# A change to a kernel

A Trainium2 kernel in raw Bass. Each change is traced through the code before it is run; then its result is given, and at the end why.

## The inputs

From the reference program:

~~~python
kernel_name = 'mk_xattn_ffn_d2_seqx_r8_65f710'
~~~

The reference program's inputs, by name, type and shape:

~~~text
x: float32 [64, 128, 128]
ctx_1024: float32 [64, 77, 128]
L0_xattn_Wq: float32 [128, 128]
L0_xattn_bq: float32 [128]
L0_xattn_Wk: float32 [128, 128]
L0_xattn_bk: float32 [128]
L0_xattn_Wv: float32 [128, 128]
L0_xattn_bv: float32 [128]
L0_xattn_Wo: float32 [128, 128]
L0_xattn_bo: float32 [128]
L0_ffn_norm1_w: float32 [128]
L0_ffn_norm2_w: float32 [128]
L0_ffn_Wq: float32 [128, 128]
L0_ffn_Wdkv: float32 [64, 128]
L0_ffn_Wuk: float32 [128, 64]
L0_ffn_Wuv: float32 [128, 64]
L0_ffn_Wo: float32 [128, 128]
L0_ffn_ln_g: float32 [64]
L0_ffn_ln_b: float32 [64]
L0_ffn_gate_w: float32 [4, 128]
L0_ffn_gate_b: float32 [4]
L0_ffn_W1: float32 [4, 512, 128]
L0_ffn_b1: float32 [4, 512]
L0_ffn_W2: float32 [4, 128, 512]
L0_ffn_b2: float32 [4, 128]
L1_xattn_Wq: float32 [128, 512]
L1_xattn_Wk: float32 [128, 512]
L1_xattn_Wv: float32 [128, 512]
L1_xattn_Wo: float32 [512, 128]
L1_xattn_bo: float32 [128]
L1_ffn_router_w: float32 [8, 128]
L1_ffn_expert_w1: float32 [8, 512, 128]
L1_ffn_expert_w2: float32 [8, 128, 512]
~~~

## The kernel

This version passes the check below. Parts that the changes do not touch are left out, as marked.

~~~python
import numpy as np
from contextlib import ExitStack
import concourse.bass as bass
from concourse import mybir
F32 = mybir.dt.float32
F16 = mybir.dt.float16
BF16 = mybir.dt.bfloat16
U16 = mybir.dt.uint16
ALU = mybir.AluOpType
ACT = mybir.ActivationFunctionType
AX = mybir.AxisListType
P = 128
D = 128
NB = 64
KC = 77
GB = 4
NG = NB // GB
TG = GB * P
H = 16
HD = D // H
HQ = 4
WH_ = 8
# ... lines 23 to 26 left out
FC = FF // P
# ... lines 28 to 30 left out
SPLIT_COLS = [
    ("ctx", NB * KC),
    ("a_q", D), ("a_k", D), ("a_v", D), ("a_o", D), ("a_bo", D),
    ("m_q", D), ("m_qs", D), ("m_kv", LAT), ("m_k", D), ("m_ks", D), ("m_v", D), ("m_o", D),
    ("w_q", WHID), ("w_k", WHID), ("w_v", WHID), ("w_o", WHID), ("w_bo", D),
    ("gate", E0), ("gate_b", E0), ("router", E1), ("b2", E0 * D),
# ... lines 37 to 48 left out
def lin(g, mult, add=0):
    i, c = g
    return mult * c + add if i is None else i * (2 * mult) + (mult * c + add)
# ... lines 52 to 55 left out
def wait(engine, semaphore, value):
    if isinstance(value, int) and value <= 0:
        return
    engine.wait_ge(semaphore, value)
# ... lines 60 to 69 left out
class Parts:
    def __init__(self, hi, lo):
        self.hi, self.lo = hi, lo
    def of(self, name, start, width, rows=P):
        a = OFF[name] + start
        return self.hi[:rows, bass.ds(a, width)], self.lo[:rows, bass.ds(a, width)]
def product(pe, out, left, right, first=True, last=True, check=True):
    (lh, ll), (rh, rl) = left, right
    kw = {} if check else {"skip_group_check": True}
    pe.matmul(out, lh, rh, start=first, stop=False, **kw)
    pe.matmul(out, lh, rl, start=False, stop=False, **kw)
    return pe.matmul(out, ll, rh, start=False, stop=last, **kw)
def split_columns(nc, src, n_cols, hi, lo):
    n = n_cols // CH
    with ExitStack() as ctx:
# ... lines 85 to 95 left out
        def _(act):
            for c in range(n):
                act.wait_ge(loaded[c % 2], 16 * (c // 2 + 1))
                act.activation(hi[:, c * CH:(c + 1) * CH], stage[:, c % 2, :], ACT.Copy).then_inc(hi_done, 1)
# ... lines 100 to 112 left out
def narrow_attention(nc, c, X, Y, latent):
    W, SM = c["parts"], c["small"]
# ... lines 115 to 118 left out
    with ExitStack() as ctx:
        def sb(name, shape, dt):
            return ctx.enter_context(nc.sbuf_tensor(f"{tag}_{name}", shape, dt))
# ... lines 122 to 125 left out
        Qd = sb("Qd", [P, 2, HQ, HQ, TG], F16)
        Ks = sb("Ks", [P, 2, HQ, GB * NK], F16)
        qh, ql = sb("qh", [P, TG], F16), sb("ql", [P, TG], F16)
        kh, kl = sb("kh", [P, GB * NK], F16), sb("kl", [P, GB * NK], F16)
# ... lines 130 to 132 left out
        xn = sb("xn", [P, GB, D], F32)
        xh, xl = sb("xh", [P, TG], F16), sb("xl", [P, TG], F16)
        mx = sb("mx", [P, H], F32)
        ng = sb("ng", [P, H], F16)
        mT = sb("mT", [P, 2, P], F16)
# ... lines 138 to 140 left out
        On = sb("On", [P, D], F32)
        oh, ol = sb("oh", [P, P], F16), sb("ol", [P, P], F16)
        if latent:
            sq, ms = sb("sq", [P, D], F32), sb("ms", [P, GB], F32)
# ... lines 145 to 150 left out
            lh, ll = sb("lh", [LAT, TG], F16), sb("ll", [LAT, TG], F16)
        pM = pb("pM", [P, H // 2, P])
        pS = pb("pS", [P, H // 2, P])
        pV = pb("pV", [P, HQ, P])
        pO = pb("pO", [P, 512])
        pP = pb("pP", [P, 512])
        pT = pb("pT", [P, 512])
        pTh = pT[:, 0:P // 2].bitcast(F16)
# ... lines 159 to 169 left out
        oh_done, ol_done, wo_ready, res_done = sem("oh_done"), sem("ol_done"), sem("wo_ready"), sem("res_done")
# ... lines 171 to 186 left out
        def slot(b, half, g, nxt, nxt2):
# ... lines 188 to 190 left out
            return (what, shift(g, 1), 1) if what and nxt else (None, None, 0)
# ... lines 192 to 194 left out
        def walk(engine, begin, step, finish):
            begin()
            groups(engine, lambda g, p, nxt, nxt2: [step(g, p, b, nxt, nxt2) for b in range(GB)])
# ... lines 198 to 204 left out
        def _(pe):
            pe.wait_ge(zeroed, 8)
            def project(what, g, p):
# ... lines 208 to 213 left out
                elif what in ("q", "qs"):
                    wait(pe, evac, use(g, "x") + 1)
                    mm = product(pe, pP[:, :TG], W.of(f"{tag}_{what}", 0, D), (xh[:], xl[:]))
                elif what in ("k", "ks") and not latent:
                    mm = product(pe, pP[:, :GB * KC], W.of("a_k", 0, D), W.of("ctx", lin(g, GB * KC), GB * KC))
                elif what in ("k", "ks"):
                    pe.wait_ge(lat_lo, lin(g, 1, 1))
                    mm = product(pe, pP[:, :TG], W.of(f"m_{what}", 0, D, LAT), (lh[:], ll[:]))
                elif what == "v":
                    for b in range(GB):
                        if latent:
                            s = slice(b * P, (b + 1) * P)
                            mm = product(pe, pP[:, s], (lh[:, s], ll[:, s]), W.of("m_v", 0, D, LAT))
                        else:
                            mm = product(pe, pP[:KC, b * P:(b + 1) * P], W.of("ctx", lin(g, GB * KC, b * KC), KC),
                                         W.of("a_v", 0, D))
                elif what == "lat":
                    wait(pe, evac, use(g, "x") + 1)
                    for b in range(GB):
                        s = slice(b * P, (b + 1) * P)
                        mm = product(pe, pP[:, b * LAT:(b + 1) * LAT], (xh[:, s], xl[:, s]), W.of("m_kv", 0, LAT))
# ... lines 235 to 257 left out
            def scores(g, p, b, half):
                wait(pe, exp_done, lin(g, 2 * GB, 2 * b + half))
                if half == 0:
                    pe.wait_ge(mt_kept, lin(g, GB, b + 1))
                for gg in range(2):
                    hg = 2 * half + gg
                    pe.matmul(pS[:NK, 4 * gg:4 * gg + 4, :], Ks[:, p, hg, b * NK:(b + 1) * NK],
                              Qd[:, p, hg, :, b * P:(b + 1) * P], start=True, stop=False, skip_group_check=True)
                    if latent:
                        pe.matmul(pS[:, 4 * gg:4 * gg + 4, :], c["id16"][:].bitcast(BF16), c["maskS"][:].bitcast(BF16), start=False, stop=False,
                                  skip_group_check=True)
                    for j in range(HQ):
                        mm = pe.matmul(pS[:NK, 4 * gg + j, :], c["sel"][:, HQ * hg + j, :NK], mT[:, b % 2, :],
                                       start=False, stop=(j == HQ - 1), skip_group_check=True)
                mm.then_inc(s_ready, 1)
            def values(g, p, b):
# ... lines 274 to 277 left out
                for hg in range(HQ):
                    for j in range(HQ):
                        h = HQ * hg + j
                        mm = pe.matmul(pV[32 * j:32 * j + HD + 1, hg, :], V[:NK, p, b, h, :], PT[:NK, b % 2, h, :],
                                       start=True, stop=True)
                mm.then_inc(pv_ready, 1)
            def turn_heads(g, b):
                pe.wait_ge(os_kept, lin(g, GB, b + 1))
                wait(pe, res_done, lin(g, GB, b))
# ... lines 287 to 289 left out
            def turn_output(g, b):
                pe.wait_ge(on_done, lin(g, GB, b + 1))
                pe.transpose(pO[:, :P], On[:], c["ident"][:]).then_inc(t2_ready, 1)
            def project_output(g, b):
                pe.wait_ge(oh_done, lin(g, GB, b + 1))
                pe.wait_ge(ol_done, lin(g, GB, b + 1))
                if latent:
                    mm = product(pe, pO[:, :D], (oh[:], ol[:]), W.of("m_o", 0, D))
                else:
                    product(pe, pO[:, :D], (oh[:], ol[:]), W.of("a_o", 0, D), last=False)
                    bh, bl = W.of("a_bo", 0, D)
                    pe.matmul(pO[:, :D], c["row0"][:], bh, start=False, stop=False)
                    mm = pe.matmul(pO[:, :D], c["row0"][:], bl, start=False, stop=True)
                mm.then_inc(wo_ready, 1)
# ... lines 304 to 308 left out
            def step(g, p, b, nxt, nxt2):
                gn, pn, bn = (g, p, b + 1) if b < GB - 1 else (shift(g, 1), 1 - p, 0)
                gp, pp, bp = (g, p, b - 1) if b else (shift(g, -1), 1 - p, GB - 1)
                more = nxt or b < GB - 1
                before = b > 0 or not is_first(g)
                max_transpose(g, p, b)
                what, gw, far = slot(b, 0, g, nxt, nxt2)
# ... lines 316 to 321 left out
                scores(g, p, b, 0)
# ... lines 323 to 326 left out
                what, gw, far = slot(b, 1, g, nxt, nxt2)
                if what:
                    project(what, gw, None)
                if before:
                    turn_output(gp, bp)
                scores(g, p, b, 1)
                if before:
                    project_output(gp, bp)
            def finish():
# ... lines 336 to 338 left out
                turn_output(g, GB - 1)
                project_output(g, GB - 1)
            walk(pe, begin, step, finish)
        @block.scalar
        def _(act):
            def part(what, g):
                u = use(g, what)
                if what == "x":
                    act.wait_ge(used, u + 1)
                    if latent:
                        act.activation(xh[:], pP[:, :TG], ACT.Copy, scale=SM("n1")).then_inc(hi_made, 1)
                    else:
                        act.activation(xh[:], pP[:, :TG], ACT.Copy).then_inc(hi_made, 1)
# ... lines 352 to 356 left out
                elif what in ("qs", "ks"):
# ... lines 358 to 360 left out
                    act.activation(dst[:], t1[:], ACT.Copy).then_inc(hi_made, 1)
                elif what == "latT":
                    act.wait_ge(evac, u + 1)
                    act.activation(lh[:], lt[:], ACT.Copy).then_inc(hi_made, 1)
# ... lines 365 to 377 left out
            def keep_heads(g, b):
                act.wait_ge(pv_ready, lin(g, GB, b + 1))
                wait(act, t1_ready, lin(g, GB, b))
                act.activation(Os[:], pV[:], ACT.Copy).then_inc(os_kept, 1)
            def output_hi(g, b):
                act.wait_ge(t2_ready, lin(g, GB, b + 1))
                wait(act, wo_ready, lin(g, GB, b))
                if latent:
                    act.activation(oh[:], pO[:, :P], ACT.Copy).then_inc(oh_done, 1)
                else:
                    act.activation(oh[:], pO[:, :P], ACT.Identity, bias=SM("bv")).then_inc(oh_done, 1)
# ... lines 389 to 396 left out
            def step(g, p, b, nxt, nxt2):
                gp, pp, bp = (g, p, b - 1) if b else (shift(g, -1), 1 - p, GB - 1)
                before = b > 0 or not is_first(g)
                what, gw, far = slot(b, 0, g, nxt, nxt2)
# ... lines 401 to 407 left out
                what, gw, far = slot(b, 1, g, nxt, nxt2)
                if what:
                    part(what, gw)
                if before:
                    output_hi(gp, bp)
                exps(g, p, b, 1)
            def finish():
                g = (None, NG - 1)
                keep_heads(g, GB - 1)
                output_hi(g, GB - 1)
            walk(act, begin, step, finish)
        @block.vector
        def _(dve):
# ... lines 421 to 519 left out
            def output_lo(g, b):
                dve.wait_ge(oh_done, lin(g, GB, b + 1))
                if latent:
                    dve.tensor_tensor(ol[:], pO[:, :P], oh[:], ALU.subtract).then_inc(ol_done, 1)
                else:
                    dve.scalar_tensor_tensor(ol[:], pO[:, :P], SM("bv"), oh[:], ALU.add,
                                             ALU.subtract).then_inc(ol_done, 1)
            def residual(g, b):
                n = bass.ds(lin(g, GB, b), 1)
                dve.wait_ge(wo_ready, lin(g, GB, b + 1))
                R = Y if latent else X
                dve.tensor_tensor(R[:, n, :], pO[:, :D].rearrange("p (o d) -> p o d", o=1), R[:, n, :],
                                  ALU.add).then_inc(res_done, 1)
            def begin():
# ... lines 534 to 538 left out
                dve.memset(pV[:], 0.0).then_inc(zeroed, 1)
# ... lines 540 to 552 left out
            def step(g, p, b, nxt, nxt2):
                gn, pn, bn = (g, p, b + 1) if b < GB - 1 else (shift(g, 1), 1 - p, 0)
                gp, pp, bp = (g, p, b - 1) if b else (shift(g, -1), 1 - p, GB - 1)
                more = nxt or b < GB - 1
# ... lines 557 to 560 left out
                what, gw, far = slot(b, 0, g, nxt, nxt2)
# ... lines 562 to 574 left out
                what, gw, far = slot(b, 1, g, nxt, nxt2)
                if what:
                    part(what, gw, (p + far) % 2)
                if before:
                    output_lo(gp, bp)
                    residual(gp, bp)
            def finish():
                g = (None, NG - 1)
                divide(g, GB - 1)
                output_lo(g, GB - 1)
                residual(g, GB - 1)
            walk(dve, begin, step, finish)
        @block.gpsimd
        def _(pool):
# ... lines 589 to 603 left out
            def squares(g):
                root(g, lambda: pool.wait_ge(sq_done, lin(g, GB, GB)), own_count(g, "squares"), ms[:], rr[:],
                     1.0 / D, RMS_EPS, rv[:], ms_done)
# ... lines 607 to 624 left out
                    latents(g)
            def begin():
                if not latent:
                    rows((None, 0))
                    rows((None, 1))
                    return
                for what, k in start:
                    if what == "x":
                        rows((None, k))
                        squares((None, k))
                    rope(what, (None, k))
            def step(g, p, b, nxt, nxt2):
                if b == 0 and nxt2:
                    rows(shift(g, 2))
                if not latent:
                    return
                if b == 1 and nxt2:
                    squares(shift(g, 2))
                for half_ in (0, 1):
                    what, gw, far = slot(b, half_, g, nxt, nxt2)
                    if what:
                        rope(what, gw)
            walk(pool, begin, step, lambda: None)
        @block.sync
        def _(sp):
            sp.wait_ge(zeroed, 8)
            def stack(g, p, what):
                if what == "q":
                    sp.wait_ge(rope_lo, lin(g, 2, 1)) if latent else sp.wait_ge(evac, use(g, "q") + 1)
                else:
                    sp.wait_ge(rope_lo, lin(g, 2, 2)) if latent else sp.wait_ge(evac, use(g, "k") + 1)
                settle(sp, c)
                wait(sp, s_ready, lin(g, 2 * GB, -2 * GB))
                settle(sp, c)
                for j in range(HQ):
                    for r in range(3):
                        if what == "q":
                            src = (qh, qh, ql)[r]
                            dst = Qd[32 * j + HD * r:32 * j + HD * (r + 1), p, :, j, :]
                        else:
                            src = (kh, kl, kh)[r]
                            dst = Ks[32 * j + HD * r:32 * j + HD * (r + 1), p, :, :]
                        sp.dma_start(dst, src[32 * j:32 * j + 32, :]).then_inc(q_sent if what == "q" else k_sent, 16)
            def begin():
                stack((None, 0), 0, "q")
                stack((None, 0), 0, "k")
            def step(g, p, b, nxt, nxt2):
                if b == 0 and nxt:
                    stack(shift(g, 1), 1 - p, "q")
                    stack(shift(g, 1), 1 - p, "k")
            walk(sp, begin, step, lambda: None)
    if latent:
        add_rows(nc, X, Y)
def add_rows(nc, X, Y):
    with nc.semaphore("rows_added") as added, nc.Block() as block:
        @block.vector
        def _(dve):
            for n in range(0, NB, 8):
                last = dve.tensor_tensor(X[:, n:n + 8, :], X[:, n:n + 8, :], Y[:, n:n + 8, :], ALU.add)
            last.then_inc(added, 1)
            dve.wait_ge(added, 1)
def wide_attention(nc, c, X):
    W = c["parts"]
    HB = WH_ // 2
    with ExitStack() as ctx:
        def sb(name, shape, dt):
            return ctx.enter_context(nc.sbuf_tensor(f"w_{name}", shape, dt))
        def pb(name, shape, dt=F32):
            return ctx.enter_context(nc.psum_tensor(f"w_{name}", shape, dt))
        def sem(name):
            return ctx.enter_context(nc.semaphore(f"w_{name}"))
        stats, aggr = sb("stats", [P, GB, 6], F32), sb("aggr", [P, GB, 2], F32)
        var, rstd = sb("var", [P, GB], F32), sb("rstd", [P, GB], F32)
        xn = sb("xn", [P, GB, D], F32)
        xh, xl = sb("xh", [P, TG], F16), sb("xl", [P, TG], F16)
        Qh, Ql = sb("Qh", [P, 2, HB, TG], F16), sb("Ql", [P, 2, HB, TG], F16)
        Kh, Kl = sb("Kh", [P, 2, HB, 2, GB * KC], F16), sb("Kl", [P, 2, HB, 2, GB * KC], F16)
        V = sb("V", [P, 2, WH_, WD + 1], F32)
        mx = sb("mx", [P, WH_], F32)
        ng = sb("ng", [P, WH_], F16)
# ... lines 705 to 711 stand in the diff
        heads_out = pV[:, :, :HB * (WD + 1)].rearrange("p b (h d) -> p b h d", d=WD + 1)
        pP = pb("pP", [P, 512])
        pT = pb("pT", [P, 512])
        zeroed, x_norm, ln_st, ln_agg, ln_rstd = (sem("zeroed"), sem("x_norm"), sem("ln_st"), sem("ln_agg"),
                                                  sem("ln_rstd"))
        own, used, hi_made, evac = sem("own"), sem("used"), sem("hi_made"), sem("evac")
        v_kept = sem("v_kept")
        m_ready, m_max, neg, mt_ready, mt_kept = (sem("m_ready"), sem("m_max"), sem("neg"), sem("mt_ready"),
                                                  sem("mt_kept"))
        s_ready, exp_done, pv_ready, rec_done, o_done = (sem("s_ready"), sem("exp_done"), sem("pv_ready"),
                                                         sem("rec_done"), sem("o_done"))
        o_turned = sem("o_turned")
        oh_done, ol_done, wo_ready, res_done = sem("oh_done"), sem("ol_done"), sem("wo_ready"), sem("res_done")
        block = ctx.enter_context(nc.Block())
        LEAD, USES = 2 + 2 * HB, 3 * GB + 1
        def use(g, what, b=0):
            if is_start(g, what):
                return {"x": 0 if g[1] == 0 else LEAD - 1, "q": 1 + 2 * b, "k": 2 + 2 * b}[what]
            if what == "x":
                return lin(g, USES, LEAD - 2 * USES + 3 * GB)
            if what == "v":
                if g[0] is None and g[1] == NG - 1:
                    return LEAD + USES * (NG - 1) - 1 + b
                return lin(g, USES, LEAD + 3 * b + 2)
            return lin(g, USES, LEAD - USES + 3 * b + (what == "k"))
        def is_start(g, what):
            return g[0] is None and (what == "x" and g[1] < 2 or what in "qk" and g[1] == 0)
        def values_before(g, what, b):
            if is_start(g, what):
                return 0
            if what == "x":
                return lin(g, GB, -GB)
            return lin(g, GB, b) if what == "v" else lin(g, GB, b - GB)
        def by_vector(g, what, b=0):
            if is_start(g, what):
                return use(g, what, b) + 1
            if what == "x":
                return lin(g, 2 * GB + 1, LEAD - 2 * (2 * GB + 1) + 2 * GB + 1)
            if what == "v":
                if g[0] is None and g[1] == NG - 1:
                    return LEAD + (2 * GB + 1) * (NG - 1) - 1
                return lin(g, 2 * GB + 1, LEAD + 2 * b + 2)
            return lin(g, 2 * GB + 1, LEAD - (2 * GB + 1) + 2 * b + (what == "k") + 1)
        def earlier(g, b, by):
            if b >= by:
                return g, b - by
            return None if is_first(g) else (shift(g, -1), b - by + GB)
        def walk(engine, begin, step, finish):
            begin()
            groups(engine, lambda g, p, nxt, nxt2: [step(g, p, b, nxt, nxt2) for b in range(GB)])
            finish()
        start = [("x", 0, 0)] + [(w, 0, b) for b in range(HB) for w in "qk"] + [("x", 1, 0)]
        @block.tensor
        def _(pe):
            pe.wait_ge(zeroed, 4)
            def project(what, g, b):
                wait(pe, evac, by_vector(g, what, b) - (what != "v"))
                wait(pe, v_kept, values_before(g, what, b))
                if what == "x":
                    pe.wait_ge(x_norm, lin(g, GB, GB))
                    for t in range(GB):
                        mm = pe.transpose(pP[:, t * P:(t + 1) * P], xn[:, t, :], c["ident"][:])
                elif what == "q":
                    wait(pe, evac, by_vector(g, "x"))
                    mm = product(pe, pP[:, :TG], W.of("w_q", b * P, P), (xh[:], xl[:]))
                elif what == "k":
                    mm = product(pe, pP[:, :GB * KC], W.of("w_k", b * P, P), W.of("ctx", lin(g, GB * KC), GB * KC))
                else:
                    mm = product(pe, pP[:KC, :], W.of("ctx", lin(g, GB * KC, b * KC), KC), W.of("w_v", 0, WHID))
                mm.then_inc(used, 1)
            def maxima(g, p, b):
                wait(pe, m_max, lin(g, GB, b))
                if b == 0:
                    pe.wait_ge(evac, by_vector(g, "k", HB - 1))
                for k in range(HB):
                    mm = pe.matmul(pM[:, 2 * k:2 * k + 2, :KC], Qh[:, p, k, b * P:(b + 1) * P],
                                   Kh[:, p, k, :, b * KC:(b + 1) * KC], start=True, stop=True)
                mm.then_inc(m_ready, 1)
            def max_transpose(g, b):
                pe.wait_ge(neg, lin(g, GB, b + 1))
                wait(pe, res_done, lin(g, GB, b - 2))
                pe.transpose(pT[:, :P // 2].bitcast(F16)[:WH_, :], ng[:], c["ident16"][:]).then_inc(mt_ready, 1)
            def scores(g, p, b):
                wait(pe, exp_done, lin(g, GB, b))
                q, k = slice(b * P, (b + 1) * P), slice(b * KC, (b + 1) * KC)
# ... lines 797 to 802 stand in the diff
                                   start=False, stop=h % HB == HB - 1, skip_group_check=True)
                mm.then_inc(s_ready, 1)
            def values(g, b):
                pe.wait_ge(exp_done, lin(g, GB, b + 1))
                wait(pe, ol_done, lin(g, GB, b))
                pe.wait_ge(v_kept, lin(g, GB, b + 1))
                for h in range(WH_):
                    mm = pe.matmul(heads_out[:, h // HB, h % HB, :], PT[:KC, b % 2, h, :], V[:KC, b % 2, h, :],
                                   start=True, stop=True)
                mm.then_inc(pv_ready, 1)
            def turn_output(g, b):
                pe.wait_ge(o_done, lin(g, GB, b + 1))
                for k in range(HB):
                    mm = pe.transpose(pV[:, 1, k * P:(k + 1) * P], O[:, k * P:(k + 1) * P], c["ident"][:])
                mm.then_inc(o_turned, 1)
            def project_output(g, b, maxima_before):
                pe.wait_ge(oh_done, lin(g, GB, b + 1))
# ... lines 820 to 826 stand in the diff
            def begin():
                for what, k, b in start:
                    project(what, (None, k), b)
                maxima((None, 0), 0, 0)
                max_transpose((None, 0), 0)
# ... lines 832 to 852 stand in the diff
                if b == GB - 1 and nxt2:
                    project("x", shift(g, 2), 0)
            def finish():
                g = (None, NG - 1)
# ... lines 857 to 862 stand in the diff
        def _(act):
            def part(what, g, p, b):
                act.wait_ge(used, use(g, what, b) + 1)
                if what == "x":
                    act.activation(xh[:], pP[:, :TG], ACT.Copy).then_inc(hi_made, 1)
                elif what == "q":
                    act.activation(Qh[:, p, b, :], pP[:, :TG], ACT.Copy).then_inc(hi_made, 1)
                elif what == "k":
                    act.activation(Kh[:WD, p, b, 0, :], pP[:WD, :GB * KC], ACT.Copy)
                    act.activation(Kh[WD:, p, b, 1, :], pP[WD:, :GB * KC], ACT.Copy).then_inc(hi_made, 1)
                else:
                    wait(act, pv_ready, lin(g, GB, b - 1))
                    act.activation(V[:KC, b % 2, :, :WD], pP[:KC, :].rearrange("k (h d) -> k h d", h=WH_),
                                   ACT.Copy).then_inc(v_kept, 1)
            def exps(g, b):
                act.wait_ge(s_ready, lin(g, GB, b + 1))
                wait(act, pv_ready, lin(g, GB, b - 1))
                act.activation(PT[:KC, b % 2, :, :], pS[:KC], ACT.Exp,
# ... lines 881 to 888 stand in the diff
                    part(what, (None, k), k, b)
            def step(g, p, b, nxt, nxt2):
# ... lines 891 to 900 stand in the diff
            walk(act, begin, step, lambda: output_hi((None, NG - 1), GB - 1))
        @block.vector
        def _(dve):
            def norm_stats(g, start=0, count=GB):
                for b in range(start, start + count):
                    dve.bn_stats(stats[:, b, :], X[:, bass.ds(lin(g, GB, b), 1), :]).then_inc(ln_st, 1)
                for b in range(start, start + count):
                    dve.wait_ge(ln_st, lin(g, GB, b + 1))
                    settle(dve, c)
                    dve.bn_aggr(aggr[:, b, :], stats[:, b, :]).then_inc(ln_agg, 1)
            def norm_rows(g, start=0, count=GB):
                dve.wait_ge(ln_rstd, lin(g, 1, 1))
                if not is_first(g):
                    dve.wait_ge(used, use(shift(g, -1), "x") + 1)
                for b in range(start, start + count):
                    dve.tensor_scalar(xn[:, b:b + 1, :], X[:, bass.ds(lin(g, GB, b), 1), :], aggr[:, b, 0:1],
                                      rstd[:, b:b + 1], ALU.subtract, ALU.mult).then_inc(x_norm, 1)
            def part(what, g, p, b):
                dve.wait_ge(hi_made, by_vector(g, what, b))
                if what == "x":
                    dve.tensor_tensor(xl[:], pP[:, :TG], xh[:], ALU.subtract).then_inc(evac, 1)
                elif what == "q":
                    dve.tensor_tensor(Ql[:, p, b, :], pP[:, :TG], Qh[:, p, b, :], ALU.subtract).then_inc(evac, 1)
                else:
                    for o in range(2):
                        half = slice(WD * o, WD * (o + 1))
                        tt = dve.tensor_tensor(Kl[half, p, b, o, :], pP[half, :GB * KC], Kh[half, p, b, o, :],
                                               ALU.subtract)
                    tt.then_inc(evac, 1)
            def take_max(g, b):
                dve.wait_ge(m_ready, lin(g, GB, b + 1))
                wait(dve, neg, lin(g, GB, b))
                dve.tensor_reduce(out=mx[:], in_=pM[:, :, :KC], op=ALU.max,
                                  axis=AX.X).then_inc(m_max, 1)
                dve.wait_ge(m_max, lin(g, GB, b + 1))
                wait(dve, mt_ready, lin(g, GB, b))
                dve.tensor_scalar(ng[:], mx[:], -1.0 / SHIFT, None, ALU.mult).then_inc(neg, 1)
            def keep_max(g, b):
                dve.wait_ge(mt_ready, lin(g, GB, b + 1))
                wait(dve, s_ready, lin(g, GB, b - 1))
                dve.tensor_copy(mT[:WH_, b % 2, :], pT[:, :P // 2].bitcast(F16)[:WH_, :]).then_inc(mt_kept, 1)
            def divide(g, b):
                dve.wait_ge(pv_ready, lin(g, GB, b + 1))
                dve.reciprocal(rec[:], heads_out[:, :, :, WD:]).then_inc(rec_done, 1)
                dve.wait_ge(rec_done, lin(g, GB, b + 1))
                wait(dve, o_turned, lin(g, GB, b))
                dve.tensor_tensor(O[:].rearrange("p (b h d) -> p b h d", b=2, h=HB), heads_out[:, :, :, :WD],
# ... lines 948 to 954 stand in the diff
                dve.wait_ge(wo_ready, lin(g, GB, b + 1))
                dve.tensor_tensor(X[:, n, :], pT[:, :D].rearrange("p (o d) -> p o d", o=1), X[:, n, :],
                                  ALU.add).then_inc(res_done, 1)
            def begin():
                dve.memset(mT[:].bitcast(F32), 0.0).then_inc(zeroed, 1)
                dve.memset(V[:], 1.0).then_inc(zeroed, 1)
                dve.memset(Kh[:].bitcast(F32), 0.0).then_inc(zeroed, 1)
                dve.memset(Kl[:].bitcast(F32), 0.0).then_inc(zeroed, 1)
                dve.wait_ge(zeroed, 4)
                for what, k, b in start:
                    if what == "x":
                        norm_stats((None, k))
                        norm_rows((None, k))
                    part(what, (None, k), k, b)
                take_max((None, 0), 0)
                keep_max((None, 0), 0)
            def step(g, p, b, nxt, nxt2):
                gn, bn = (g, b + 1) if b < GB - 1 else (shift(g, 1), 0)
# ... lines 973 to 994 stand in the diff
                g = (None, NG - 1)
                residual(g, GB - 2)
                divide(g, GB - 1)
                output_lo(g, GB - 1)
                residual(g, GB - 1)
            walk(dve, begin, step, finish)
        @block.gpsimd
        def _(pool):
            def rows(g):
                pool.wait_ge(ln_agg, lin(g, GB, GB))
                wait(pool, x_norm, lin(g, GB, 0))
                settle(pool, c)
                pool.tensor_scalar(var[:], aggr[:, :, 1], 1.0, LN_EPS, ALU.mult, ALU.add).then_inc(own, 1)
                pool.wait_ge(own, lin(g, 1, 1))
                pool.tensor_tensor(rstd[:], var[:], c["mhalf"][:, 0:GB], ALU.pow).then_inc(ln_rstd, 1)
            rows((None, 0))
            rows((None, 1))
            groups(pool, lambda g, p, nxt, nxt2: rows(shift(g, 2)) if nxt2 else None)
def route(nc, c, S, XH, XL, WR, second):
    W, SM = c["parts"], c["small"]
    E = E1 if second else E0
    tag = "e1" if second else "e0"
    gate = "router" if second else "gate"
    with ExitStack() as ctx:
        def sb(name, shape, dt):
            return ctx.enter_context(nc.sbuf_tensor(f"{tag}r_{name}", shape, dt))
        def sem(name):
            return ctx.enter_context(nc.semaphore(f"{tag}r_{name}"))
        stats, aggr = sb("stats", [P, 2, GB, 6], F32), sb("aggr", [P, 2, GB, 2], F32)
        ms, var, rstd = sb("ms", [P, 2, GB], F32), sb("var", [P, 2, GB], F32), sb("rstd", [P, 2, GB], F32)
        sq = sb("sq", [P, D], F32)
        xn = sb("xn", [P, 2, GB, D], F32)
        LG = sb("LG", [P, NB, E], F32)
        a_, b_, c_ = (sb(k, [P, NB, E], F32) for k in "abc")
        v1, v2, d1, d2 = (sb(k, [P, NB], F32) for k in ("v1", "v2", "d1", "d2"))
        pX = ctx.enter_context(nc.psum_tensor(f"{tag}r_pX", [P, 2, TG], F32))
        pL = ctx.enter_context(nc.psum_tensor(f"{tag}r_pL", [P, 2, 512], F32))
        st, agg, root, rstd_done, rows = sem("st"), sem("agg"), sem("root"), sem("rstd_done"), sem("rows")
        turned, hi_made, lo_made, scored, kept = sem("turned"), sem("hi_made"), sem("lo_made"), sem("scored"), sem("kept")
        picked, asked, exp_done = sem("picked"), sem("asked"), sem("exp_done")
        block = ctx.enter_context(nc.Block())
        def every(engine, step):
            groups(engine, lambda g, p, nxt, nxt2: step(g, p))
        def ahead(engine, early, late):
            early((None, 0), 0)
            groups(engine, lambda g, p, nxt, nxt2: (early(shift(g, 1), 1 - p) if nxt else None, late(g, p)))
        @block.tensor
        def _(pe):
            def turn(g, p):
                pe.wait_ge(rows, lin(g, 1, 1))
                wait(pe, lo_made, lin(g, 1, -1))
                for t in range(GB):
                    mm = pe.transpose(pX[:, p, t * P:(t + 1) * P], xn[:, p, t, :], c["ident"][:])
                mm.then_inc(turned, 1)
            def score(g, p):
                pe.wait_ge(lo_made, lin(g, 1, 1))
                wait(pe, kept, lin(g, 1, -1))
                for t in range(GB):
                    rows_ = bass.ds(lin(g, TG, t * P), P)
                    out = pL[:, p, t * E:(t + 1) * E]
                    mm = product(pe, out, (XH[:, rows_], XL[:, rows_]), W.of(gate, 0, E), last=second)
                    if not second:
                        gh, gl = W.of("gate_b", 0, E)
                        pe.matmul(out, c["row0"][:], gh, start=False, stop=False)
                        mm = pe.matmul(out, c["row0"][:], gl, start=False, stop=True)
                mm.then_inc(scored, 1)
            ahead(pe, turn, score)
        @block.scalar
        def _(act):
            def squares(g, p):
                wait(act, rstd_done, lin(g, 1, -1))
                for t in range(GB):
                    wait(act, agg, lin(g, GB, t))
                    act.activation(sq[:], S[:, bass.ds(lin(g, GB, t), 1), :], ACT.Square,
                                   accum_out=ms[:, p, t:t + 1]).then_inc(agg, 1)
            def hi(g, p):
                act.wait_ge(turned, lin(g, 1, 1))
                out = XH[:, bass.ds(lin(g, TG), TG)]
                if second:
                    act.activation(out, pX[:, p, :], ACT.Copy).then_inc(hi_made, 1)
                else:
                    act.activation(out, pX[:, p, :], ACT.Copy, scale=SM("n2")).then_inc(hi_made, 1)
# ... lines 1077 to 1083 left out
        def _(pool):
            def roots(g, p):
# ... lines 1086 to 1089 left out
                pool.tensor_scalar(var[:, p, :], src, 1.0 if second else 1.0 / D, LN_EPS if second else RMS_EPS,
# ... lines 1091 to 1095 left out
        def _(dve):
# ... lines 1097 to 1129 left out
            def step(g, p, nxt, nxt2):
                if second and nxt2:
                    statistics(shift(g, 2), p)
                if nxt:
# ... lines 1134 to 1142 left out
            def over(v):
                return v[:].rearrange("p (n o) -> p n o", o=1).to_broadcast([P, NB, E])
            def first_max(values, value, onehot, work):
                then(dve.tensor_reduce(out=value[:], in_=values[:], op=ALU.max, axis=AX.X))
                then(dve.tensor_tensor(work[:], values[:], over(value), ALU.is_equal))
                then(dve.tensor_tensor(work[:], work[:], c["first"][:, :, :E].to_broadcast([P, NB, E]), ALU.mult))
# ... lines 1149 to 1166 left out
def experts(nc, c, X, XH, XL, WR, second, parts):
    W, SM = c["parts"], c["small"]
# ... lines 1169 to 1171 left out
    with ExitStack() as ctx:
        def sem(name):
            return ctx.enter_context(nc.semaphore(f"{tag}x_{name}"))
        gh = ctx.enter_context(nc.sbuf_tensor(f"{tag}_gh", [P, NU, TG], F16))
        gl = ctx.enter_context(nc.sbuf_tensor(f"{tag}_gl", [P, NU, TG], F16))
        g32 = ctx.enter_context(nc.sbuf_tensor(f"{tag}_g32", [P, NA, TG], F32))
        pU = ctx.enter_context(nc.psum_tensor(f"{tag}_pU", [P, NU, TG], F32))
        pY = ctx.enter_context(nc.psum_tensor(f"{tag}_pY", [P, 2, GB, D], F32))
# ... lines 1180 to 1182 left out
        def _(pe):
            with pe.Fori(0, NG, 1) as g:
                def raise_(u):
# ... lines 1186 to 1188 left out
                    product(pe, pU[:, u % NU, :], parts(0, e * FF + f * P, P), (XH[:, toks], XL[:, toks])).then_inc(up, 1)
                def lower(u):
# ... lines 1191 to 1194 left out
                    for t in range(GB):
                        out = pY[:, e % 2, t, :]
                        ts = slice(t * P, (t + 1) * P)
                        mm = product(pe, out, (gh[:, u % NU, ts], gl[:, u % NU, ts]), parts(1, e * FF + f * D, D),
                                     first=f == 0 and t == 0, last=f == FC - 1 and (second or False), check=False)
                        if f == FC - 1 and not second:
                            bh, bl = W.of("b2", e * D, D)
# ... lines 1202 to 1225 left out
        def _(dve):
            with dve.Fori(0, NG, 1) as g:
                def add(e):
                    dve.wait_ge(down, g * U + (e + 1) * FC)
                    for t in range(GB):
                        n = bass.ds(g * GB + t, 1)
                        last = dve.scalar_tensor_tensor(X[:, n, :], pY[:, e % 2, t:t + 1, :], WR[:, n, e], X[:, n, :],
                                                        ALU.mult, ALU.add)
                    last.then_inc(summed, 1)
# ... lines 1235 to 1240 left out
def build(nc, ins, out, stop=99):
    ctx = ExitStack()
    with ctx:
        def sb(name, shape, dt):
            return ctx.enter_context(nc.sbuf_tensor(name, shape, dt))
        X = sb("X", [P, NB, D], F32)
        YW = sb("YW", [P, NB * D], F32)
        Y = YW[:].rearrange("p (n d) -> p n d", n=NB)
        SH, SL = sb("SH", [P, NSPLIT], F16), sb("SL", [P, NSPLIT], F16)
        small = sb("small", [P, NSMALL], F32)
        c = {
# ... lines 1252 to 1254 left out
            "ident": sb("ident", [P, P], F32), "ident16": sb("ident16", [P, P], F16), "id16": sb("identb", [P, P], U16),
            "maskM": sb("maskM", [P, HQ, P], U16), "maskS": sb("maskS", [P, HQ, P], U16),
            "sel": sb("sel", [P, H, P], F16), "row0": sb("row0", [P, P], F16),
            "cos": sb("cos", [P, P], F32), "sin": sb("sin", [P, P], F32), "mhalf": sb("mhalf", [P, 8], F32), "first": sb("first", [P, 1, E1], F32),
        }
        load_all(nc, [(X[:], ins["x"].rearrange("n t d -> t n d")), (small[:], ins["small"])]
                 + [(c[k][:], ins[k]) for k in ("ident", "ident16", "id16", "maskM", "maskS", "sel", "row0", "cos",
                                               "sin", "mhalf", "first")], "first")
# ... lines 1263 to 1266 left out
        def moe(second, S, parts):
            with (nc.sbuf_tensor(f"XH{second}", [P, NB * P], F16) as XH, nc.sbuf_tensor(f"XL{second}", [P, NB * P], F16) as XL,
                  nc.sbuf_tensor(f"WR{second}", [P, NB, E1 if second else E0], F32) as WR):
                route(nc, c, S, XH, XL, WR, second)
                experts(nc, c, X, XH, XL, WR, second, parts)
        if stop > 2:
            moe(False, Y, lambda k, a, n: c["parts"].of(("w1a", "w2a")[k], a, n))
        if stop > 3:
            wide_attention(nc, c, X)
        if stop > 4:
            late = YW[:].bitcast(F16)
# ... lines 1278 to 1285 left out
def shape_constants():
# ... lines 1287 to 1301 left out
    return {"ident": np.eye(P, dtype=f), "ident16": np.eye(P, dtype=np.float16), "id16": b16(np.eye(P)),
            "maskM": tile4(maskM), "maskS": tile4(maskM.T), "sel": sel, "row0": row0,
            "cos": cos.astype(f), "sin": sin.astype(f), "mhalf": np.full((P, 8), -0.5, f),
            "first": np.ascontiguousarray(np.broadcast_to(f(E1) - np.arange(E1, dtype=f), (P, 1, E1)))}
def lay_out(a):
    f = np.float32
    r = np.arange(D)
# ... lines 1309 to 1313 left out
    up = lambda w: w.transpose(2, 0, 1).reshape(D, -1)
    down = lambda w: w.reshape(w.shape[0], D, FC, P).transpose(3, 0, 2, 1).reshape(P, -1)
    cols = {
        "ctx": a["ctx_1024"].transpose(2, 0, 1).reshape(D, -1),
# ... lines 1318 to 1323 left out
        "w_o": a["L1_xattn_Wo"].reshape(FC, P, D).transpose(1, 0, 2).reshape(P, -1), "w_bo": row(a["L1_xattn_bo"]),
# ... lines 1325 to 1349 left out
~~~

## The check

Each version is built for the chip and then run in the instruction-level simulator with its race detector on. The run must end, and the outputs must be finite and agree with the reference within bounds. A version can fail by a data race, a semaphore race, a deadlock, NaN or inf, wrong values, a read of memory that it has not written, or a refusal by the build. The simulator fills memory that was never written with NaN and refuses most reads of bytes that still belong to an earlier tile.

## Change 1, to the kernel above

~~~diff
--- before.py
+++ after.py
@@ -705,7 +705,7 @@
         mT = sb("mT", [P, 2, P], F16)
         PT = sb("PT", [P, 2, WH_, P], F32)
         rec, O = sb("rec", [P, 2, HB, 1], F32), sb("O", [P, WHID], F32)
-        oh, ol = sb("oh", [P, HB, P], F16), sb("ol", [P, HB, P], F16)
+        oh, ol = sb("oh", [P, 2, HB, P], F16), sb("ol", [P, 2, HB, P], F16)
         pM = pb("pM", [P, WH_, P])
         pS = pb("pS", [P, WH_, P])
         pV = pb("pV", [P, 2, 512])
@@ -797,6 +797,7 @@
                 for h in range(WH_):
                     product(pe, pS[:KC, h, :], (Kh[:, p, h // 2, h % 2, k], Kl[:, p, h // 2, h % 2, k]),
                             (Qh[:, p, h // 2, q], Ql[:, p, h // 2, q]), first=h % HB == 0, last=False, check=False)
+            def shift_scores(g, b):
                 pe.wait_ge(mt_kept, lin(g, GB, b + 1))
                 for h in range(WH_):
                     mm = pe.matmul(pS[:KC, h, :], c["sel"][:, h, :KC], mT[:, b % 2, :],
@@ -820,7 +821,7 @@
                 pe.wait_ge(ol_done, lin(g, GB, b + 1))
                 pe.wait_ge(mt_kept, maxima_before)
                 for k in range(HB):
-                    product(pe, pT[:, :D], (oh[:, k, :], ol[:, k, :]), W.of("w_o", k * D, D), first=k == 0, last=False)
+                    product(pe, pT[:, :D], (oh[:, b % 2, k, :], ol[:, b % 2, k, :]), W.of("w_o", k * D, D), first=k == 0, last=False)
                 bh, bl = W.of("w_bo", 0, D)
                 pe.matmul(pT[:, :D], c["row0"][:], bh, start=False, stop=False)
                 pe.matmul(pT[:, :D], c["row0"][:], bl, start=False, stop=True).then_inc(wo_ready, 1)
@@ -832,21 +833,22 @@
             def step(g, p, b, nxt, nxt2):
                 gn, pn, bn = (g, p, b + 1) if b < GB - 1 else (shift(g, 1), 1 - p, 0)
                 one, two = earlier(g, b, 1), earlier(g, b, 2)
-                if two:
-                    project_output(*two, lin(g, GB, b + 1))
                 if one:
                     values(*one)
                 if nxt:
                     project("q", shift(g, 1), b)
                 if b < GB - 1:
                     maxima(gn, pn, bn)
+                scores(g, p, b)
+                if one:
+                    turn_output(*one)
                 if nxt:
                     project("k", shift(g, 1), b)
-                scores(g, p, b)
+                shift_scores(g, b)
+                if two:
+                    project_output(*two, lin(g, GB, b + 1))
                 if nxt and b == GB - 1:
                     maxima(gn, pn, bn)
-                if one:
-                    turn_output(*one)
                 project("v", g, b)
                 if nxt or b < GB - 1:
                     max_transpose(gn, bn)
@@ -857,6 +859,7 @@
                 project_output(g, GB - 2, NB)
                 values(g, GB - 1)
                 turn_output(g, GB - 1)
+                pe.wait_ge(res_done, NB - 1)
                 project_output(g, GB - 1, NB)
             walk(pe, begin, step, finish)
         @block.scalar
@@ -881,8 +884,8 @@
                                scale=float(WD) ** -0.5).then_inc(exp_done, 1)
             def output_hi(g, b):
                 act.wait_ge(o_turned, lin(g, GB, b + 1))
-                wait(act, wo_ready, lin(g, GB, b))
-                act.activation(oh[:].rearrange("p k t -> p (k t)"), pV[:, 1, :], ACT.Copy).then_inc(oh_done, 1)
+                wait(act, wo_ready, lin(g, GB, b - 1))
+                act.activation(oh[:, b % 2].rearrange("p k t -> p (k t)"), pV[:, 1, :], ACT.Copy).then_inc(oh_done, 1)
             def begin():
                 act.wait_ge(zeroed, 4)
                 for what, k, b in start:
@@ -891,10 +894,11 @@
                 one = earlier(g, b, 1)
                 if nxt:
                     part("q", shift(g, 1), 1 - p, b)
+                if one:
+                    output_hi(*one)
+                if nxt:
                     part("k", shift(g, 1), 1 - p, b)
                 exps(g, b)
-                if one:
-                    output_hi(*one)
                 part("v", g, p, b)
                 if b == GB - 1 and nxt2:
                     part("x", shift(g, 2), p, 0)
@@ -948,7 +952,7 @@
                                   rec[:].to_broadcast([P, 2, HB, WD]), ALU.mult).then_inc(o_done, 1)
             def output_lo(g, b):
                 dve.wait_ge(oh_done, lin(g, GB, b + 1))
-                dve.tensor_tensor(ol[:].rearrange("p k t -> p (k t)"), pV[:, 1, :], oh[:].rearrange("p k t -> p (k t)"),
+                dve.tensor_tensor(ol[:, b % 2].rearrange("p k t -> p (k t)"), pV[:, 1, :], oh[:, b % 2].rearrange("p k t -> p (k t)"),
                                   ALU.subtract).then_inc(ol_done, 1)
             def residual(g, b):
                 n = bass.ds(lin(g, GB, b), 1)
@@ -973,22 +977,22 @@
                 one, two = earlier(g, b, 1), earlier(g, b, 2)
                 if nxt2:
                     (norm_stats if b < 2 else norm_rows)(shift(g, 2), 2 * (b % 2), 2)
-                if two:
-                    residual(*two)
                 if one:
                     divide(*one)
                 if nxt:
                     part("q", shift(g, 1), 1 - p, b)
                 if b < GB - 1:
                     take_max(gn, bn)
+                if one:
+                    output_lo(*one)
                 if nxt:
                     part("k", shift(g, 1), 1 - p, b)
+                if two:
+                    residual(*two)
                 if nxt and b == GB - 1:
                     take_max(gn, bn)
                 if nxt or b < GB - 1:
                     keep_max(gn, bn)
-                if one:
-                    output_lo(*one)
                 if b == GB - 1 and nxt2:
                     part("x", shift(g, 2), p, 0)
             def finish():
~~~

### Trace

1. Hunks in order.
 - `oh, ol` grow from `[P, HB, P]` to `[P, 2, HB, P]` F16, which adds 1024 bytes per partition each.
 - `scores` is split: the matmuls using `sel` and `mT`, with the `mt_kept` wait and the `s_ready` increment, become `shift_scores`. Both write `pS`.
 - `project_output` reads `oh`/`ol` at `b % 2` and writes `pT`.
 - PE `step` is reordered: values(n-1), project q, maxima, scores, turn_output(n-1), project k, shift_scores, project_output(n-2), maxima at b=3, project v, max_transpose(n+1).
 - PE `finish` gains `pe.wait_ge(res_done, NB - 1)` before the last `project_output`.
 - ACT `output_hi` writes slot `b % 2`, its `wo_ready` wait is one lower, and it moves between parts q and k.
 - DVE `output_lo` uses slot `b % 2` and moves up to before part k. `residual` moves down to after part k.
 Below, n = 4g + b, and NB = 64.

2. Shapes. HB = 4, so `oh[:, b % 2, k, :]` is [128,128], a legal stationary operand. `oh[:, b % 2].rearrange("p k t -> p (k t)")` is [128,512], which matches `pV[:, 1, :]`. The growth is 2 KiB in total. The allocation total cannot be formed from the printed lines.

3. Is a slot of `oh` overwritten while `project_output` still reads it? `output_hi(n-1)` waits `wo_ready` ≥ n-2, which is project_output(n-3), the last reader of that parity. For n=6, output_hi(5) waits `wo_ready` ≥ 4, so project_output(3) is complete. GB = 4 is even, so parity carries across groups. `output_lo` follows `oh_done` for the same index, so it inherits the order. Closed by `wait(act, wo_ready, lin(g, GB, b - 1))`. Every slot is written before its read through `oh_done` and `ol_done` ≥ index+1.

4. Does splitting the score group break accumulation? `pS` is [P,8,128] F32, two banks with four heads each. `first=h % HB == 0` clears each bank once. Between the halves PE writes `pV` bank 1 (turn_output) and `pP` (project k). By the Trainium skill's PSUM page, a first matmul clears only its own bank on the quadrants written, so `pS` keeps its bits. `exps(n)` waits `s_ready` ≥ n+1, incremented only at the end of `shift_scores`. Closed.

5. Is there a deadlock in a middle step, n=6 (g=1, b=2)?
 - PE: values(5) needs exp_done ≥ 6, ol_done ≥ 5 and v_kept ≥ 6, all from step 5. project q and maxima(7) follow, then scores(6) with exp_done ≥ 6. turn_output(5) needs o_done ≥ 6 from divide(5), which needs only values(5) and o_turned ≥ 5.
 - project k needs the evacuation of q. DVE part q comes right after divide and needs ACT part q, which is first in ACT's step.
 - ACT output_hi(5) needs o_turned ≥ 6, and PE reaches that without needing ACT's later work. DVE output_lo(5) follows oh_done ≥ 6. Part k then proceeds on ACT and DVE.
 - shift_scores(6) needs mt_kept ≥ 7, from keep_max(6) in step 5. project_output(4) needs oh_done and ol_done ≥ 5, from step 5. residual(4) then needs wo_ready ≥ 5.
 - max_transpose(7) needs neg ≥ 8 and res_done ≥ 5. take_max(7) and residual(4) both precede keep_max(7).
 At b=3, the second `take_max` follows residual on DVE, and `maxima` follows project_output on PE. No cycle appears. The `used` order stays q, k, v, so the counts in `use` hold.

6. `pV`. turn_output(n-1) overwrites bank 1 after o_done ≥ n, when divide has finished reading. values(n) in the next step overwrites `pV` after ol_done ≥ n, so output_lo(n-1) is past it; ACT's copy precedes that through oh_done. Closed.

7. `pT`, one bank, has two writers (max_transpose, project_output) and two DVE readers (keep_max, residual). In the loop, project_output(n-2) waits mt_kept ≥ n+1, so keep_max(n) has read. What holds it off residual(n-3)? PE's max_transpose(n), issued in step n-1, waits `res_done` ≥ n-2, and residual(n-3) supplies that count. For n=6, max_transpose(6) waits res_done ≥ 4, which is residual(3). Closed for every step that follows a max_transpose.

8. The tail. Step 63 has b=3 and no `nxt`, so `if nxt or b < GB - 1` skips max_transpose there. PE's order is: scores(63), turn_output(62), shift_scores(63), project_output(61), project v(63), then in `finish` project_output(62). Is residual(61) ordered before project_output(62) overwrites `pT[:, :D]`?
 - project_output(62) waits oh_done ≥ 63, ol_done ≥ 63 and mt_kept ≥ 64.
 - ol_done = 63 comes from output_lo(62). In DVE's step 63 the order is now divide(62), output_lo(62), residual(61), so ol_done = 63 is posted before residual(61) even starts.
 - mt_kept = 64 comes from keep_max(63), in DVE step 62, earlier still.
 - oh_done = 63 comes from ACT's output_hi(62), which depends on o_turned and wo_ready, never on res_done.

9. Does project v(63), in between, supply the order? Its evac value for the last group is LEAD + 9·15 − 1 = 144 with LEAD = 10, after subtracting nothing for "v". The q, k and x evacuations that make it up precede step 63, since `nxt` is false there. Its v_kept ≥ 63 is ACT's part v(62), which waits only on pv_ready and used. Neither reaches residual(61). PE's last res_done wait before this is in max_transpose(63), for 61, meaning residual(60).

10. Does the added `pe.wait_ge(res_done, NB - 1)` cover it? It stands after project_output(62), values(63) and turn_output(63). It orders residual(62) before project_output(63), which ol_done ≥ 64 already orders, because DVE's `finish` runs residual(62) before output_lo(63). It comes too late for residual(61). With the removed DVE order, residual(61) preceded output_lo(62), so ol_done ≥ 63 carried this dependency; the move took it away.

11. Consequence. residual(61) starts on wo_ready ≥ 62 and reads `pT[:, :D]`. PE's next write to `pT`, the first matmul of project_output(62), is separated only by project v's matmuls and waits that may already hold. Nothing orders the read with the write. Both touch one bank on all quadrants, and the Trainium skill's PSUM page says a TensorE write beside a VectorE access there needs a semaphore guard. A slow residual could also lose its values, but the missing order is present on every schedule.

12. Forecast. Buffer rotation, the score split and the steady-state waits close. The remaining fault is the unordered pair residual(61) reading `pT` and project_output(62) writing it in the tail. It should be reported as a data race, ahead of any wrong value.

Verdict before the run: it fails with a data race (chance of passing: 8 in 100).

### Result

The version failed with a data race.

~~~text
PsumBankConflict: PSUM bank conflict (core 0): PE WRITE(w_pT) and the earlier DVE READ(w_pT) both use PSUM bank 7, partitions 0-31, and nothing orders them: the earlier instruction is DVE instruction #3433 and engine PE is only synchronized with DVE instructions through #3432.
Prior Instruction I-13645 : DVE TensorTensor wait:S[w_wo_ready]>=62 out=[dt.float32@X_set+7808:[[8192, 128], [1, 128]]] in=[dt.float32@w_pT_set:[[512, 128], [1, 128]], dt.float32@X_set+7808:[[8192, 128], [1, 128]]] op=AluOpType.add  update:S[w_res_done]++1
Current Instruction I-12285 :  PE Matmult wait:S[w_mt_kept]>=64 out=[dt.float32@w_pT_set:[[512, 128], [1, 128]]] in=[dt.float16@SH_set+7936:[[13312, 128], [1, 128]], dt.float16@w_oh_set:[[1024, 128], [1, 128]]] start_tensor_calc=True stop_tensor_calc=False tile_size=(128, 128) tile_position=(0, 0) 
~~~

## Trying a fix

Steps 8 to 11 found this. DVE #3433, waiting `w_wo_ready` >= 62, is residual(61) reading `w_pT`; the PE Matmult at `w_mt_kept` >= 64 opens project_output(62). DVE #3432 is output_lo(62). PE must await residual(61), whose count is 62, or `NB - 2`.

~~~diff
--- before.py
+++ after.py
@@ -857,4 +857,5 @@
             def finish():
                 g = (None, NG - 1)
+                pe.wait_ge(res_done, NB - 2)
                 project_output(g, GB - 2, NB)
                 values(g, GB - 1)
~~~

The wait for 62 orders residual(61) before project_output(62) writes `pT`. It can be met: residual(61)'s own wait is for project_output(61), issued in PE's step 63, and divide(62) and output_lo(62), ahead of it on DVE, need nothing behind the new wait. The uncounted increment to 63 needs project_output(62), which follows the wait, so no semaphore race arises. The existing wait for 63 stays and guards the last projection. The steady-state reuse of `pT`, `pV` and both `oh` slots recounts as ordered; the main risk is a hidden later fault. Chance of passing: 91 in 100.

The patched version passed the check.

The run confirms that the wait for 62 orders `residual(61)` before `project_output(62)` and that no later fault stops the check; the patched version was not run on a chip. The patch cures the fault. It leaves the loop as the change made it and adds order only in the tail. The wait for `NB - 1`, kept from the change, adds no order, since `ol_done` ≥ 64 already follows `residual(62)`. No other place needs mending.

## Why change 1 failed

The deciding rule, from the message and the Trainium skill's PSUM page, is that PE and DVE accesses to one bank and quadrant need ordering. The original kernel was protected because `residual` stood ahead of `output_lo` in the DVE step, so `ol_done` carried the order. By that page, a run on a chip would go wrong if they overlap: a collision error and wrong read data. This was not run on a chip.

The trace in hindsight. The forecast of the trace was right. Steps 8 to 10 decided it and hold: `ol_done` ≥ 63 does not cover `residual(61)`, no `max_transpose` stands in step 63, and the added wait comes too late. The recount agrees: `evac` 10 + 9·15 − 1 = 144, `v_kept` ≥ 63, last `res_done` wait 61. The patched version shows that the remaining rearrangement, steps 3 to 6, satisfies this check. It adds no wait inside the loop, so its pass also bears out step 7, which rests on the `res_done` wait in `max_transpose`. The trace named no second fault.

To carry over. When a read of a shared PSUM bank is moved after the instruction whose semaphore the next writer waits on, recheck every wait that carried that order, and trace the last iteration separately, where a skipped instruction may take the substitute wait with it.
